# A change to a kernel

A Trainium2 kernel in Tile. Each change is traced through the code before it is run; then its result is given, and at the end why.

## The inputs

From the reference program:

~~~python
kernel_name = 'mk_xattn_seq_d4_seqx_r8_5ddc14'
~~~

The reference program's inputs, by name, type and shape:

~~~text
x: float32 [4, 256, 256]
ctx_2048: float32 [4, 256, 256]
mask_BxS2_bf1: bool [4, 256]
mask_BxS2_ik0: int32 [4, 256]
mask_Bx1xSxS2_ff0: float32 [4, 1, 256, 256]
L0_xattn_ln1_scale: float32 [256]
L0_xattn_ln1_offset: float32 [256]
L0_xattn_wq1: float32 [256, 2048]
L0_xattn_bq1: float32 [2048]
L0_xattn_wk1: float32 [256, 2048]
L0_xattn_bk1: float32 [2048]
L0_xattn_wv1: float32 [256, 2048]
L0_xattn_bv1: float32 [2048]
L0_xattn_wo1: float32 [2048, 256]
L0_xattn_bo1: float32 [256]
L0_xattn_bias_k1: float32 [1, 1, 16, 128]
L0_xattn_bias_v1: float32 [1, 1, 16, 128]
L0_xattn_ln2_scale: float32 [256]
L0_xattn_ln2_offset: float32 [256]
L0_xattn_wq2: float32 [256, 2048]
L0_xattn_bq2: float32 [2048]
L0_xattn_wk2: float32 [256, 2048]
L0_xattn_bk2: float32 [2048]
L0_xattn_wv2: float32 [256, 2048]
L0_xattn_bv2: float32 [2048]
L0_xattn_wo2: float32 [2048, 256]
L0_xattn_bo2: float32 [256]
L0_xattn_bias_k2: float32 [1, 1, 16, 128]
L0_xattn_bias_v2: float32 [1, 1, 16, 128]
L0_xattn_ln_mlp_scale: float32 [256]
L0_xattn_ln_mlp_offset: float32 [256]
L0_xattn_w_fc1: float32 [256, 1024]
L0_xattn_b_fc1: float32 [1024]
L0_xattn_w_fc2: float32 [1024, 256]
L0_xattn_b_fc2: float32 [256]
L1_xattn_ln1_w: float32 [256]
L1_xattn_ln1_b: float32 [256]
L1_xattn_q_w: float32 [256, 256]
L1_xattn_q_b: float32 [256]
L1_xattn_k_w: float32 [256, 256]
L1_xattn_k_b: float32 [256]
L1_xattn_v_w: float32 [256, 256]
L1_xattn_v_b: float32 [256]
L1_xattn_cproj_w: float32 [256, 256]
L1_xattn_cproj_b: float32 [256]
L1_xattn_ln2_w: float32 [256]
L1_xattn_ln2_b: float32 [256]
L1_xattn_fc_w: float32 [256, 1024]
L1_xattn_fc_b: float32 [1024]
L1_xattn_proj_w: float32 [1024, 256]
L1_xattn_proj_b: float32 [256]
L2_xattn_q_w: float32 [256, 256]
L2_xattn_q_b: float32 [256]
L2_xattn_kv_w: float32 [256, 512]
L2_xattn_kv_b: float32 [512]
L2_xattn_out_w: float32 [256, 256]
L2_xattn_out_b: float32 [256]
L2_xattn_postnorm_w: float32 [256]
L2_xattn_mlp_w1: float32 [256, 1024]
L2_xattn_mlp_b1: float32 [1024]
L2_xattn_mlp_w2: float32 [1024, 256]
L2_xattn_mlp_b2: float32 [256]
L3_xattn_Wq: float32 [256, 256]
L3_xattn_bq: float32 [256]
L3_xattn_Wk: float32 [256, 64]
L3_xattn_bk: float32 [64]
L3_xattn_Wv: float32 [256, 64]
L3_xattn_bv: float32 [64]
L3_xattn_Wo: float32 [256, 256]
L3_xattn_bo: float32 [256]
L3_xattn_gamma: float32 [256]
L3_xattn_beta: float32 [256]
~~~

## The kernel

This version passes the check below. Parts that the changes do not touch are left out, as marked.

~~~python
import math
from contextlib import ExitStack
import concourse.bass as bass
import concourse.tile as tile
from concourse import mybir
from concourse.masks import make_identity
from concourse._compat import with_exitstack
F32 = mybir.dt.float32
AF = mybir.ActivationFunctionType
ALU = mybir.AluOpType
AX = mybir.AxisListType
PSUM = bass.MemoryType.PSUM
P = 128
B, S, D = 4, 256, 256
NT = B * S // P
# ... lines 16 to 26 left out
_CS = {}
for _n, _r in _CS_PARTS:
    _CS[_n] = (sum(r for _, r in _CS_PARTS[: len(_CS)]), _r)
_CS_ROWS = sum(r for _, r in _CS_PARTS)
# ... lines 31 to 37 left out
_RB = {}
# ... lines 39 to 42 left out
def kernel_body(ctx: ExitStack, tc: tile.TileContext, a: dict, out: bass.AP):
    nc = tc.nc
    const = ctx.enter_context(tc.tile_pool(name="const", bufs=1))
    xp = ctx.enter_context(tc.tile_pool(name="xp", bufs=3))
    hp = ctx.enter_context(tc.tile_pool(name="hp", bufs=1))
    sm = ctx.enter_context(tc.tile_pool(name="sm", bufs=4))
# ... lines 49 to 71 left out
    X = xp.tile([P, NT, D], F32, tag="X", name="X0")
# ... lines 73 to 76 left out
    craw = xp.tile([P, NT, D], F32, tag="X", name="craw")
    for i in range(2):
        nc.scalar.dma_start(craw[:, 4 * i : 4 * i + 4, :], c_t[:, 4 * i : 4 * i + 4, :])
    def columns(rows, n, name):
        pt = bank("pj")
        nc.tensor.transpose(pt[:, :n], rows, ident[:n, :n])
        cols = const.tile([P, n], F32, tag=name, name=name)
# ... lines 84 to 86 left out
    for i in range(2):
        rows = sm.tile([_C0_ROWS, P], F32, tag="rows", name=f"rows{i}", bufs=2)
        nc.gpsimd.dma_start(rows, a[f"cols{i + 1}"])
        cols0.append(columns(rows, _C0_ROWS, f"cols0_{i}"))
    rows = sm.tile([_CS_ROWS + 2, P], F32, tag="rows", name="rows_s", bufs=2)
# ... lines 92 to 98 left out
    def col(name):
        at, n = _CS[name]
# ... lines 101 to 103 left out
    def row(name):
        at, n = _RB[name]
# ... lines 106 to 116 left out
    SHIFT, HIDDEN = (16, 0), (17, 1)
    def feature_major(src, dst, half, scale=None, offset=None):
# ... lines 119 to 133 left out
    def ln_stats(src, eps):
        mv = sm.tile([P, NT, 2], F32, tag="mv", name="mv")
        for tt in range(NT):
            st = sm.tile([P, nc.vector.BN_STATS_DIM], F32, tag="st", name="st")
# ... lines 138 to 143 left out
    def layer_norm_T(src, scale, offset):
        mv, rstd = ln_stats(src, eps5)
        hT = hp.tile([P, 2, NT * P], F32, tag="hT", name="hT")
        for half in range(2):
            xn = [l0.tile([P, D], F32, tag="xn", name="xn", bufs=6) for _ in range(4)]
            for i in range(4):
                tt = 4 * half + i
# ... lines 151 to 157 left out
        dst = xp.tile([P, NT, D], F32, tag="X", name=f"X_{name}")
        for tt in range(NT):
# ... lines 160 to 167 left out
    NG, HG = 4, 4
# ... lines 169 to 171 left out
    with tc.tile_pool(name="l0", bufs=2) as l0:
        for li in range(2):
            n = li + 1
            cols = cols0[li]
# ... lines 176 to 180 left out
            for hg in range(NG):
# ... lines 182 to 192 left out
                at = _C0["bias_v"] + hg * HG
# ... lines 194 to 198 left out
                for bp in range(2):
                    tok = slice(bp * 512, (bp + 1) * 512)
                    V = l0.tile([P, 4, 512], F32, tag="V", name="V")
                    for i in range(4):
                        pt = bank("pj")
                        at = (4 * bp + i) * P
                        for k in range(2):
                            nc.tensor.matmul(
                                pt, ctxT[:, k, at : at + P], wv[:, k, :], start=(k == 0), stop=(k == 1)
                            )
                        nc.vector.tensor_tensor(V[:, i, :], pt, bvb, ALU.add)
                    qT = l0.tile([P, HG, 512], F32, tag="qT", name="qT")
                    kT = l0.tile([P, HG, 2, S + 1], F32, tag="kT", name="kT")
                    for h in range(HG):
# ... lines 213 to 217 left out
                        nc.vector.tensor_scalar(
                            qT[:, h, :], pt, cols[:, _C0["bq"] + hh : _C0["bq"] + hh + 1], QS,
# ... lines 220 to 224 left out
                        nc.scalar.activation(
                            kT[:, h, :, :S], pt.rearrange("p (b s) -> p b s", b=2), AF.Identity,
                            bias=cols[:, _C0["bk"] + hh : _C0["bk"] + hh + 1],
                        )
                    for bb in range(2):
                        at = _C0["bias_k"] + hg * HG
                        nc.gpsimd.tensor_copy(kT[:, :, bb, S], cols[:, at : at + HG])
                    for bb in range(2):
                        b = 2 * bp + bb
                        E = []
                        for qt in range(2):
                            e = l0.tile([P, HG, S + 1], F32, tag="E", name="E", bufs=4)
                            nm = sm.tile([P, HG], F32, tag="nm", name="nm")
                            rs = sm.tile([P, HG], F32, tag="rs", name="rs")
                            for h in range(HG):
                                pt = bank("s")
                                at = bb * S + qt * P
                                nc.tensor.matmul(
                                    pt[:, : S + 1], qT[:, h, at : at + P], kT[:, h, bb, :],
                                    start=True, stop=True,
                                )
                                nc.vector.tensor_reduce(
                                    nm[:, h : h + 1], pt[:, : S + 1], AX.X, ALU.max, negate=True
                                )
                                nc.scalar.activation(
                                    e[:, h, :], pt[:, : S + 1], AF.Exp,
                                    bias=nm[:, h : h + 1], accum_out=rs[:, h : h + 1],
                                )
                            rinv = sm.tile([P, HG], F32, tag="rinv", name="rinv")
# ... lines 254 to 258 left out
                            E.append(e)
                        cT = l0.tile([P, HG, S], F32, tag="cT", name="cT")
                        for h in range(HG):
                            pt = bank("et")
                            for kc in range(2):
                                for qt in range(2):
                                    nc.tensor.transpose(
                                        pt[:, kc * S + qt * P : kc * S + (qt + 1) * P],
                                        E[qt][:, h, kc * P : (kc + 1) * P], ident,
                                    )
                            eT = l0.tile([P, 2, S], F32, tag="eT", name="eT", bufs=3)
                            evac(eT.rearrange("p k q -> p (k q)"), pt)
                            pt = bank("o")
                            for kc in range(2):
                                nc.tensor.matmul(
                                    pt[:, :S], V[:, 2 * bb + kc, h * P : (h + 1) * P], eT[:, kc, :],
                                    start=(kc == 0), stop=(kc == 1),
                                )
                            evac_plus(
                                cT[:, h, :], pt[:, :S],
                                cols[:, _C0["bias_v"] + hg * HG + h : _C0["bias_v"] + hg * HG + h + 1],
                            )
                        pt = bank("o")
                        for qt in range(2):
                            q = slice(qt * P, (qt + 1) * P)
                            for h in range(HG):
                                nc.tensor.matmul(
                                    pt[:, qt * D : (qt + 1) * D], cT[:, h, q], wo[:, h, :],
# ... lines 287 to 290 left out
            X = Xn
    late = ctx.enter_context(tc.tile_pool(name="late", bufs=1))
    def late_tile(shape, tag, dtype=F32):
        return late.tile(shape, dtype, tag=tag, name=tag)
# ... lines 295 to 300 left out
    te, ve, se, ge, dma = (Pinned(e) for e in (nc.tensor, nc.vector, nc.scalar, nc.gpsimd, nc.sync))
    def pe(out, lhsT, rhs, start, stop, **more):
        te.matmul(out, lhsT, rhs, start=start, stop=stop, **more)
    def turn(out, src):
        te.transpose(out, src, ident)
    EXP, GELU, GELU_TANH = 6, 10, 11
    class Ring:
        def __init__(self, tiles):
            self.free = [(0.0, i, t) for i, t in enumerate(tiles)]
            self.n = len(tiles)
        def when(self, n):
            return sorted(self.free)[n - 1][0] if len(self.free) >= n else None
        def take(self):
            self.free.sort()
            return self.free.pop(0)
        def give(self, item, when):
            self.free.append((when, item[1], item[2]))
    class Post:
        def __init__(self, engines, ns, run, table=None, gives=()):
            self.engines, self.us, self.run, self.table, self.gives = engines, ns / 1e3, run, table, gives
    class Task:
        def __init__(self, b, shape, us, run, after=(), takes=(), posts=(), gives=(), lag=0.0, pair=None):
            self.b, self.shape, self.us, self.run = b, shape, us, run
            self.after = [t for t in after if t is not None]
            self.takes, self.posts, self.gives = takes, posts, gives
            self.lag, self.pair = lag, pair
            self.done = self.level = None
            self.then = []
            for t in self.after:
                t.then.append(self)
            tasks.append(self)
    tasks = []
# ... lines 333 to 339 stand in the diff
            w.append(late_tile([P, 2, n], f"w{layer}{part}"))
            dma.dma_start(w[-1], a[name].rearrange("(k p) n -> p k n", p=P))
        return w
    w1 = load_w(1, *((f"L1_xattn_{k}_w", D) for k in ("q", "k", "v", "cproj")))
    mlp_w1 = late_tile([P, 2, 1024], "f1"), late_tile([P, 8, D], "f2")
    fetch_mlp(mlp_w1, "L1_xattn_fc_w", "L1_xattn_proj_w")
    w2 = load_w(2, ("L2_xattn_q_w", D), ("L2_k_w", D), ("L2_v_w", D), ("L2_xattn_out_w", D))
# ... lines 347 to 358 stand in the diff
    PLUS = ring_of(2, [P, S], "plus")
    PO = [Ring([None, None]) for _ in range(2)]
    v_holds = {}
    raws = {1: late_tile([P, S], "mraw1", mybir.dt.uint8), 2: late_tile([P, S], "mraw2", mybir.dt.int32)}
    def Xb(b):
        return X[:, 2 * b : 2 * b + 2, :]
    def copied(dst, src, n, gives=()):
        def run(e):
            ve.tensor_copy(dst(), src()) if e == "DVE" else se.copy(dst(), src())
        return Post(("DVE", "ACT"), 420 if n == 256 else 680, run, gives=gives)
    def affine(dst, src, scale, bias, gives=()):
        def run(e):
            if e == "DVE":
                if scale is not None and bias is not None:
                    ve.tensor_scalar(dst(), src(), scale, bias, ALU.mult, ALU.add)
                elif scale is not None:
                    ve.tensor_scalar(dst(), src(), scale, None, ALU.mult)
                else:
                    ve.tensor_scalar(dst(), src(), bias, None, ALU.add)
            elif bias is None:
                se.activation(dst(), src(), AF.Copy, scale=scale)
            else:
                se.activation(dst(), src(), AF.Identity, bias=bias, scale=1.0 if scale is None else scale)
        return Post(("DVE", "ACT"), 500, run, gives=gives)
    def plus_row_to(b, after, dst, name):
        def run(e):
            for i in range(2):
                ge.tensor_tensor(dst()[:, i, :], dst()[:, i, :], row(name), ALU.add)
        return Task(b, None, 0, None, after, posts=[Post(("POOL",), 1450, run)])
    def norm(b, after, src, eps, mean, st, take=()):
        def stats(e):
            mv = st["mv"] = sm.tile([P, 2, 2], F32, tag="mv2", name="mv2")
            v = st["v"] = sm.tile([P, 2], F32, tag="iv", name="iv")
            for i in range(2):
                if mean:
                    s = sm.tile([P, nc.vector.BN_STATS_DIM], F32, tag="st", name="st")
                    ve.bn_stats(s, src()[:, i, :])
                    ve.bn_aggr(mv[:, i, :], s)
                else:
                    ve.tensor_tensor_reduce(
                        st["xn"]()[:, i, :], src()[:, i, :], src()[:, i, :], 1.0, 0.0, ALU.mult, ALU.add,
                        accum_out=mv[:, i, 1:2],
                    )
            if mean:
                ve.tensor_scalar(v, mv[:, :, 1], eps, None, ALU.add)
            else:
                ve.tensor_scalar(v, mv[:, :, 1], 1.0 / D, eps, ALU.mult, ALU.add)
        def root(e):
            r = st["r"] = sm.tile([P, 2], F32, tag="ir", name="ir")
            se.activation(r, st["v"], AF.Ln)
            se.activation(r, r, AF.Exp, scale=-0.5)
        def apply(e):
            v, r, mv = st["v"], st["r"], st["mv"]
            h = sm.tile([P, 2], F32, tag="ih", name="ih")
            ve.tensor_tensor(h, v, r, ALU.mult)
            ve.tensor_tensor(h, h, r, ALU.mult)
            ve.tensor_scalar(h, h, -0.5, 1.5, ALU.mult, ALU.add)
            ve.tensor_tensor(r, r, h, ALU.mult)
            st["apply"](mv, r)
        def normal(mv, r):
            for i in range(2):
                to = st["xn"]()[:, i, :]
                if mean:
                    ve.tensor_scalar(to, src()[:, i, :], mv[:, i, 0:1], r[:, i : i + 1], ALU.subtract, ALU.mult)
                else:
                    ve.tensor_scalar(to, src()[:, i, :], r[:, i : i + 1], None, ALU.mult)
        st.setdefault("apply", normal)
        t = Task(b, None, 0, None, after, takes=take, posts=[Post(("DVE",), 1100, stats)])
        t = Task(b, None, 0, None, [t], posts=[Post(("ACT",), 450, root, EXP)])
        return Task(b, None, 0, None, [t], posts=[Post(("DVE",), 1200, apply)])
    def transposed(b, after, src, st, scale=None, offset=None, gives=()):
        u = {}
        def run():
            pt = u["pt"][2]
            for fc in range(2):
                for i in range(2):
                    turn(pt[:, fc * S + i * P : fc * S + (i + 1) * P], src()[:, i, fc * P : (fc + 1) * P])
        posts = []
        for fc in range(2):
# ... lines 438 to 441 left out
            give = [(PS, u, "pt")] if fc else []
            if scale is None:
                posts.append(copied(dst, part, 256, give))
            else:
                posts.append(
                    affine(dst, part, scale[:, fc : fc + 1], offset[:, fc : fc + 1] if offset is not None else None, give)
                )
        return Task(b, "full", 0.45, run, after, takes=[(PS, u, "pt"), (HTs, st, "hT")], posts=posts, gives=gives)
    shift_tiles = [[], []]
    for i in range(4):
        t = late_tile([P, 2, P], f"shift{i}")
        nc.gpsimd.memset(t, 0.0)
        nc.gpsimd.memset(t.rearrange("p a (s c) -> p a s c", c=32)[:, :, :, HIDDEN[i % 2]], -1.0)
        shift_tiles[i % 2].append(t)
    SHIFTS = [Ring(t) for t in shift_tiles]
    class Layer:
        def __init__(self, key, w, bq, bk, bv, scale, sources, given):
# ... lines 459 to 463 left out
            self.NCK = self.NK // P
            self.sel = sel8 if key == 3 else sel16
            nh = self.nh
            self.selq = late_tile([P, nh], f"selq{key}")
            nc.gpsimd.tensor_scalar(self.selq, self.sel, scale, None, ALU.mult)
            self.bqx = late_tile([P, 2, nh], f"bqx{key}")
            self.bkx = bk if key == 3 else late_tile([P, 2, 2], f"bkx{key}")
# ... lines 471 to 478 left out
            if key != 3:
# ... lines 480 to 485 left out
                raw = late_tile([P, B * S // P], f"hraw{key}", dtype=dtype)
                with nc.allow_non_contiguous_dma(reason="a mask, once"):
                    nc.gpsimd.dma_start(raw, mask.rearrange("o (c p) -> p (o c)", p=P))
                self.hide = late_tile([P, B * S // P], f"hide{key}")
                nc.gpsimd.tensor_scalar(self.hide, raw, 0.0, HIDE, ALU.is_equal, ALU.mult)
    def attention(L, b, after, hTs, dst, dst_after, weights_at):
        key, hd, nh, NK, NCK = L.key, L.hd, L.nh, L.NK, L.NCK
        st = {}
        n = D // hd if key != 3 else 8
# ... lines 495 to 498 left out
        if key == 3:
            def fetch(e):
                dma.dma_start(st["m"][2], L.given[b, 0].rearrange("(c p) s -> p c s", p=P))
            masks = Task(b, None, 0, None, after, takes=[(M3, st, "m")], posts=[Post(("SP",), 100, fetch)], lag=4.0)
        else:
            def fetch(e):
                ge.dma_start(raws[key], L.given[0][:, b * S : (b + 1) * S].to_broadcast([P, S]))
            def hidden(e):
                ge.tensor_scalar(st["hide_r"][2], raws[key], 0.0, HIDE, ALU.is_equal, ALU.mult)
            t = Task(b, None, 0, None, after, takes=[(HIDES, st, "hide_r")], posts=[Post(("POOL",), 700, fetch)], lag=3.0)
            masks = Task(b, None, 0, None, [t], posts=[Post(("POOL",), 1000, hidden)])
        def queries(t, after, q):
# ... lines 511 to 514 left out
            posts = [
                affine(
                    lambda g=g: q["qm"]()[:, g, :], lambda: u["pt"][2][:, :S], L.selq[:, g : g + 1],
                    L.bqx[:, t, g : g + 1], [(PS, u, "pt")] if g == nh - 1 else [],
# ... lines 519 to 521 left out
            takes = [(PS, u, "pt"), (QK, q, "qk")] + ([(OT, st, "oT")] if t == 0 else [])
            return Task(b, "full", 0.86, run, after, takes=takes, posts=posts)
        def keys(t, after, q, give):
# ... lines 525 to 532 left out
            gives = [(PS, u, "pt")]
            if key == 3:
                posts = [affine(lambda: q["kx"](), lambda: u["pt"][2][:, :S], None, L.bkx[:, t : t + 1], gives)]
                return Task(b, "full", 0.86, run, after, takes=[(PS, u, "pt")], posts=posts)
            pl, posts, ready = {}, [], []
            for g in range(2):
                def plus(e, g=g):
                    ge.tensor_scalar(
# ... lines 541 to 547 left out
                last = t == 1 and g == 1
                ready.append(
                    Task(
                        b, None, 0, None, [masks], takes=[(PLUS, pl, g)], posts=[Post(("POOL",), 560, plus)],
                        gives=[(HIDES, st, "hide_r")] if last else [],
                    )
                )
                posts.append(Post(("DVE",), 480, add, gives=[(PLUS, pl, g)] + (gives if key == 1 and g else [])))
                if key == 2:
                    posts.append(
                        affine(
                            lambda g=g: q["kx"]()[:, g, S:], lambda: u["pt"][2][:, S : 2 * S], sel16[:, g : g + 1],
                            L.bkx[:, t, g : g + 1], gives if g else [],
                        )
                    )
            return Task(
                b, "full", 0.86 * len(L.sources), run, after + ready, takes=[(PS, u, "pt")], posts=posts, gives=give
            )
        def values(si, after, give):
            u = {}
            def fill(e):
                V = st[f"V{si}"][2]
                if v_holds.get(st[f"V{si}"][1]) == (key == 3):
                    return
                v_holds[st[f"V{si}"][1]] = key == 3
                ge.memset(V, 0.0 if key == 3 else 1.0)
                if key == 3:
                    ge.memset(V[:, :, 16 : 16 + 32 * n].rearrange("p j (v c) -> p j v c", c=32)[:, :, :, 8:16], 1.0)
# ... lines 576 to 582 left out
            def add(e, j):
                ve.tensor_tensor(
                    st[f"V{si}"][2][:, j, 16 : 16 + 32 * n].rearrange("p (v c) -> p v c", c=32)[:, :, :hd],
# ... lines 586 to 588 left out
            t = Task(b, None, 0, None, after, takes=[(VV, st, f"V{si}")], posts=[Post(("POOL",), 600, fill)])
            posts = [
                Post(("DVE",), 430, lambda e, j=j: add(e, j), gives=[(PS, u, "pt")] if j else []) for j in range(2)
            ]
            us = 1.73 if key != 3 else 0.6
            return Task(b, "full", us, run, [t], takes=[(PS, u, "pt")], posts=posts, gives=give)
        qs, ks = [], []
        for t in range(2):
            q = {"shift": {}}
            q["qm"] = lambda q=q: q["qk"][2][:, : nh * S].rearrange("p (g s) -> p g s", g=nh)
            if key == 3:
                q["kx"] = lambda q=q: q["qk"][2][:, nh * S : nh * S + S]
            else:
                q["kx"] = lambda q=q: q["qk"][2][:, nh * S : nh * S + 2 * NK].rearrange("p (g s) -> p g s", g=2)
            qs.append(q)
        from_hT = []
        ready = []
        for t in range(2):
            tq = queries(t, after, qs[t])
            tk = keys(t, [tq], qs[t], [])
            from_hT += [tq, tk]
            ready.append([tq, tk])
        vs = [values(si, after, []) for si in range(len(L.sources))]
        from_hT += vs
        Task(b, None, 0, None, from_hT, gives=[(HTs, hTs, "hT")])
        def ending(u, t, V_task):
            w = {}
            def turns():
# ... lines 617 to 620 left out
            def quotients(e):
                pt, xo = w["pt"][2], w["xo"][2]
                rs = sm.tile([P, 2, 2, 8], F32, tag="rs3", name="rs3")
                for r in range(2):
# ... lines 625 to 634 left out
                    else:
                        m = pt.rearrange("p (a r s c) -> p a r s c", a=2, r=2, c=32)[:, :, r, :, :]
                        ve.reciprocal(rs[:, :, r, :4], m[:, :, :, 16 * (1 - r)])
                        ve.tensor_tensor(
                            xo.rearrange("p a (s r d) -> p a r s d", r=2, d=16)[:, :, r],
                            m[:, :, :, 16 * r : 16 * r + 16],
                            rs[:, :, r, :4].rearrange("p a (s o) -> p a s o", o=1).to_broadcast([P, 2, 4, 16]),
                            ALU.mult,
# ... lines 643 to 649 stand in the diff
                    turn(w["p2"][2][:, qt * P : (qt + 1) * P], w["xo"][2][:, qt, :])
            return Task(
                b, "full", 0.25, back, [t1], takes=[(PS, w, "p2")], gives=[(XO, w, "xo")],
                posts=[copied(lambda: st["oT"][2][:, t, :], lambda: w["p2"][2][:, :S], 256, [(PS, w, "p2")])],
            )
        def saved(u):
            return copied(
                lambda: u["c"][2].rearrange("p r q -> p (r q)"), lambda: u["po"][2], 512,
                [(PS, u, "po"), (PO[key == 3], u, "pm")],
            )
        def unit8(t, q):
# ... lines 661 to 667 stand in the diff
                        for qt in range(2):
                            for i in range(2):
                                r = slice(64 * pair + 32 * i, 64 * pair + 32 * i + 32)
                                pe(
                                    v[i][2][:, qt * S : (qt + 1) * S],
                                    q["qm"]()[r, j, qt * P : (qt + 1) * P], q["kx"]()[r, :], True, True,
                                )
                            yield
                    def least(e, i, v=v):
                        v["nm", i] = sm.tile([P, 2], F32, tag="nm3", name="nm3", bufs=6)
                        for qt in range(2):
                            ve.tensor_tensor_reduce(
# ... lines 680 to 698 stand in the diff
                                to = v["eq", i][2][:, qt, :]
                                se.activation(to, to, AF.Exp, bias=v["nm", i][:, qt : qt + 1], scale=-1.0)
                        def turns(i=i, v=v):
                            for kc in range(2):
                                for qt in range(2):
                                    turn(
                                        v["t", i][2][:, kc * S + qt * P : kc * S + (qt + 1) * P],
                                        v["eq", i][2][:, qt, kc * P : (kc + 1) * P],
                                    )
                        tx = Task(b, None, 0, None, [ts], posts=[Post(("ACT",), 1000, exps, EXP)])
# ... lines 709 to 718 stand in the diff
                                gives=[(EQ, v, ("eq", i))],
                            )
                        )
                def weighted(j=j):
                    r, j2 = divmod(j, 2)
                    for kc in range(2):
                        for s in range(4):
# ... lines 726 to 739 stand in the diff
        def unit16(t, q):
            u = {"e": {}}
            per = 512 // NK
# ... lines 743 to 748 stand in the diff
                        def maxima(g=g, q0=q0, pair=pair, v=v):
                            for a in range(per):
                                for i in range(2):
                                    r = slice(64 * pair + 32 * i, 64 * pair + 32 * i + 32)
                                    pe(
                                        v[i][2][:, a * NK : (a + 1) * NK],
                                        q["qm"]()[r, g, (q0 + a) * P : (q0 + a + 1) * P], q["kx"]()[r, g, :], True, True,
                                    )
                                yield
                        def most(e, i, g=g, q0=q0, pair=pair, v=v):
                            rows = q["shift"][g][2].rearrange("p a (s c) -> p a s c", c=32)[:, :, :, SHIFT[g]]
                            ve.tensor_reduce(
# ... lines 761 to 771 stand in the diff
                                ],
                            )
                        )
                v = {}
                def turns(g=g, v=v):
                    for qt in range(2):
                        turn(v["pt"][2][:, qt * P : (qt + 1) * P], q["shift"][g][2][:, qt, :])
                def shift(e, g=g, v=v):
                    ve.tensor_tensor(q["qx"][2][:, g, :], q["qm"]()[:, g, :], v["pt"][2][:, :S], ALU.add)
# ... lines 781 to 793 stand in the diff
                        for g in range(2):
                            for i in range(2):
                                r = slice(64 * pair + 32 * i, 64 * pair + 32 * i + 32)
                                pe(
                                    v[i][2][:, g * S : (g + 1) * S], q["kx"]()[r, g, kc * P : (kc + 1) * P],
                                    q["qx"][2][r, g, :], True, True,
                                )
                            yield
# ... lines 802 to 820 stand in the diff
                    for g in range(2):
                        for s in range(4):
# ... lines 823 to 838 stand in the diff
            return ending(u, t, V_tasks[-1])
        ends = [(unit8 if key == 3 else unit16)(t, qs[t]) for t in range(2)]
        w = {}
        def project():
            for qt in range(2):
                for k in range(2):
                    pe(
                        w["pt"][2][:, qt * D : (qt + 1) * D], st["oT"][2][:, k, qt * P : (qt + 1) * P], L.w[3][:, k, :],
# ... lines 847 to 850 left out
            ve.tensor_tensor(to, w["pt"][2].rearrange("p (i d) -> p i d", i=2), base, ALU.add)
        return Task(
            b, "full", 1.73, project, ends + dst_after, takes=[(PS, w, "pt")] + weights_at,
            posts=[Post(("DVE",), 690, add, gives=[(PS, w, "pt")])], gives=[(OT, st, "oT")],
        )
    layers = {
        1: Layer(
            1, w1, col("L1_xattn_q_b"), col("L1_xattn_k_b"), row("L1_xattn_v_b"), 0.25, [ctxT],
# ... lines 859 to 869 left out
    def mlp(b, kind, after, st):
        f, b1, table, func, out_row, scale, offset = {
            0: (mlp_w0, col("L0_xattn_b_fc1"), GELU, AF.Gelu, "L0_xattn_b_fc2",
                col("L0_xattn_ln_mlp_scale"), col("L0_xattn_ln_mlp_offset")),
            1: (mlp_w1, col("L1_xattn_fc_b"), GELU_TANH, AF.Gelu_apprx_tanh, "L1_xattn_proj_b",
                col("L1_xattn_ln2_w"), col("L1_xattn_ln2_b")),
            2: (mlp_w2, col("L2_xattn_mlp_b1"), GELU_TANH, AF.Gelu_apprx_tanh, "L2_xattn_mlp_b2",
                col("L2_xattn_postnorm_w"), None),
        }[kind]
# ... lines 879 to 885 stand in the diff
        ups = []
        for half in range(2):
            u = {}
            def up(half=half, u=u):
                for j in range(4):
# ... lines 891 to 896 left out
            def act(e, j, half=half, u=u):
                m = 4 * half + j
                se.activation(
                    st["fT"][2][:, m, :], u[j // 2][2][:, j % 2 * S : (j % 2 + 1) * S], func, bias=b1[:, m : m + 1]
                )
            ups.append(
                Task(
                    b, "full", 3.45, up, [tt] + ups, takes=[(PS, u, 0), (PS, u, 1)],
                    posts=[
                        Post(
                            ("ACT",), 475, lambda e, j=j, act=act: act(e, j), table,
                            [(PS, u, j // 2)] if j % 2 else [],
# ... lines 909 to 911 left out
                    gives=[(HTs, st, "hT")] if half else [],
# ... lines 913 to 916 left out
        for i in range(2):
            u = {}
            def down(i=i, u=u):
                for m in range(8):
                    pe(u["pt"][2][:, :D], st["fT"][2][:, m, i * P : (i + 1) * P], f[1][:, m, :], m == 0, m == 7)
            def add(e, i=i, u=u):
                to = Xb(b)[:, i, :]
                ve.tensor_tensor(to, u["pt"][2][:, :D], to, ALU.add)
            downs.append(
# ... lines 926 to 932 stand in the diff
    out_t = out.rearrange("b (c p) d -> p b c d", p=P)
    def closing(b, after):
        st = {"xn": None}
        def apply(mv, r):
            for i in range(2):
                y = Xb(b)[:, i, :]
                ve.scalar_tensor_tensor(y, y, mv[:, i, 0:1], row("L3_xattn_gamma"), ALU.subtract, ALU.mult)
                ve.scalar_tensor_tensor(y, y, r[:, i : i + 1], row("L3_xattn_beta"), ALU.mult, ALU.add)
                dma.dma_start(out_t[:, b, i, :], y)
        st["apply"] = apply
        norm(b, after, lambda: Xb(b), 1e-6, True, st)
    mlp_w2 = []
    def fetch_w2(e):
        mlp_w2.extend([mw.tile([P, 2, 1024], F32, tag="f1", name="f1"), mw.tile([P, 8, D], F32, tag="f2", name="f2")])
# ... lines 947 to 961 stand in the diff
    tw2 = Task(0, None, 0, None, [t for d in at0 for t in d], posts=[Post(("SP",), 100, fetch_w2)], lag=12.0)
    for b in range(B):
        st = {}
        st["xn"] = lambda st=st: st["x"][2]
        tn = norm(b, at0[b], lambda b=b: Xb(b), 1e-5, True, st, [(EQ, st, "x")])
        tp = plus_row_to(b, [tn], lambda b=b: Xb(b), "L1_xattn_cproj_b")
        tt = transposed(
# ... lines 969 to 982 stand in the diff
        st = {}
        tt = transposed(b, m2, lambda b=b: Xb(b), st)
        tp = plus_row_to(b, [tt], lambda b=b: Xb(b), "L3_xattn_bo")
        to = attention(layers[3], b, [tt, tw3], st, lambda b=b: (Xb(b), Xb(b)), [tp], [])
        closing(b, [to])
    for t in reversed(tasks):
        t.level = t.us + sum(p.us for p in t.posts) + t.lag + 0.25 + max((n.level for n in t.then), default=0.0)
    clock = {"PE": 0.0, "DVE": 0.0, "ACT": 0.0, "POOL": 0.0, "SP": 0.0}
    table, shape, held = None, None, False
    TURN, LATE, NEAR, SOLO, TABLE, STAGGER = 0.2, 0.2, 0.06, 0.45, 2.66, 40.0
    todo = set(tasks)
    order = {t: i for i, t in enumerate(tasks)}
    count = {t: len(t.after) for t in tasks}
    open_ = [t for t in tasks if not t.after]
    def rank(t):
        return t.level - STAGGER * t.b
    def earliest(t):
        when = max([d.done + NEAR for d in t.after], default=0.0)
        need = {}
        for r, _, _ in t.takes:
# ... lines 1003 to 1008 left out
        if held and any(p.table not in (None, table) for p in t.posts):
            return None
        return when
    def emit(group, start):
        nonlocal table, shape, held
        for t in group:
            for r, h, k in t.takes:
                h[k] = r.take()
        end = start
        if group[0].shape:
            end = start + max(t.us for t in group)
            clock["PE"], shape = end, group[0].shape
            if group[0].shape == "rows":
# ... lines 1022 to 1028 left out
            end += LATE
        queue = [(t, p) for t in group for p in t.posts]
        queue.sort(key=lambda tp: tp[0].posts.index(tp[1]))
        for t in group:
            t.done = end
        for t, p in queue:
            def ends(e):
                more = TABLE if e == "ACT" and p.table not in (None, table) else 0.0
                return max(clock[e], end) + more + p.us
# ... lines 1038 to 1044 left out
            clock[e] = done
            p.run(e)
            t.done = max(t.done, done)
            for r, h, k in p.gives:
                r.give(h[k], done)
        for t in group:
            t.done += t.lag
            for r, h, k in t.gives:
                r.give(h[k], max(clock["PE"], t.done if not t.shape else 0.0))
            held = getattr(t, "holds", held) if hasattr(t, "holds") else held
            open_.remove(t)
            for n in t.then:
                count[n] -= 1
                if not count[n]:
                    open_.append(n)
    while open_:
        found = [(t, earliest(t)) for t in open_]
        found = [(t, w) for t, w in found if w is not None]
        assert found, [(t.b, t.shape, t.level) for t in open_]
        best = None
        products = []
        for t, w in found:
            if not t.shape:
                continue
            start = max(w, clock["PE"] + (TURN if t.shape != shape else 0.0))
            cost = start + (TABLE / 2 if any(p.table not in (None, table) for p in t.posts) else 0.0)
            if t.shape != "rows":
                products.append((cost, start, [t]))
                continue
            for o, v in found:
                if o.shape != "rows" or o.pair == t.pair or (o.pair < t.pair):
                    continue
                need = {}
                for r, _, _ in (*t.takes, *o.takes):
                    need[r] = need.get(r, 0) + 1
                when = [r.when(n) for r, n in need.items()]
                if None in when:
                    continue
                both = max([start, v, *when])
                more = TABLE / 2 if any(p.table not in (None, table) for p in o.posts) else 0.0
                products.append((both + max(more, cost - start), both, [t, o]))
# ... lines 1086 to 1094 stand in the diff
        else:
            emit(best[2], best[1])
_DIRECT = [
    "L0_xattn_wq1", "L0_xattn_wk1", "L0_xattn_wv1", "L0_xattn_wo1",
    "L0_xattn_wq2", "L0_xattn_wk2", "L0_xattn_wv2", "L0_xattn_wo2",
    "L0_xattn_w_fc1", "L0_xattn_w_fc2",
# ... lines 1101 to 1103 left out
    "L3_xattn_Wq", "L3_xattn_Wk", "L3_xattn_Wv", "L3_xattn_Wo", "L3_xattn_bk",
]
def kernel(**inputs):
# ... lines 1107 to 1122 left out
    for i in (1, 2):
        parts = [f"bq{i}", f"bk{i}", f"bias_k{i}", f"bias_v{i}", f"ln{i}_scale", f"ln{i}_offset"]
        given[f"cols{i}"] = _np.concatenate([v[f"L0_xattn_{p}"].reshape(-1, 128) for p in parts])
# ... lines 1126 to 1130 left out
    for name, x in given.items():
        x = _np.ascontiguousarray(x)
        arrays[f"in_{name}_dram"] = x
        aps[name] = nc.dram_tensor(
            f"in_{name}_dram", x.shape, _mybir.dt.from_np(x.dtype), kind="ExternalInput"
        ).ap()
    o = nc.dram_tensor("out_0_dram", (B, S, D), F32, kind="ExternalOutput").ap()
# ... lines 1138 to 1141 left out
~~~

## The check

Each version is built for the chip and then run in the instruction-level simulator with its race detector on. The run must end, and the outputs must be finite and agree with the reference within bounds. A version can fail by a data race, a semaphore race, a deadlock, NaN or inf, wrong values, a read of memory that it has not written, or a refusal by the build. The simulator fills memory that was never written with NaN and refuses most reads of bytes that still belong to an earlier tile. Tile gives a tile its slot at its first write; tiles of one tag take their slots in the order in which the code first writes them, while other ready work may be reordered; a deadlock over slots is found when the kernel is built.

## Change 1, to the kernel above

~~~diff
--- before.py
+++ after.py
@@ -333,7 +333,6 @@
     PS = Ring([bank(t) for t in ("pj", "s", "et", "o") for _ in range(2)])
     HT = hp.tile([P, 4, 2, S], F32, tag="hT", name="HT")
     HTs = Ring([HT[:, i] for i in range(4)])
-    FT = Ring([xp.tile([P, 8, S], F32, tag="X", name=f"fT{i}") for i in range(2)])
     def load_w(layer, *names):
         w = []
         for part, (name, n) in zip("qkvo", names):
@@ -347,12 +346,12 @@
     def ring_of(n, shape, tag):
         return Ring([late_tile(shape, f"{tag}{i}") for i in range(n)])
     QK = ring_of(4, [P, 1536], "qk")
-    VV = ring_of(4, [P, 2, 16 * 32 + 16], "V")
-    EE = ring_of(3, [P, 4, 2, S], "e")
-    QX = ring_of(3, [P, 2, S], "qx")
-    EQ = ring_of(4, [P, 2, S], "eq")
+    VV = ring_of(3, [P, 2, 16 * 32 + 16], "V")
+    EE = Ring(
+        [late_tile([P, 8, S], f"e{i}") for i in range(3)] + [xp.tile([P, 8, S], F32, tag="X", name=f"e{i}") for i in (3, 4)]
+    )
+    EQ = ring_of(8, [P, 2, S], "eq")
     OT = ring_of(3, [P, 2, S], "oT")
-    CC = ring_of(1, [P, 2, S], "c")
     XO = ring_of(1, [P, 2, P], "xo")
     M3 = ring_of(2, [P, 2, S], "m3")
     HIDES = ring_of(1, [P, S], "hide_r")
@@ -643,7 +642,7 @@
                         )
             t1 = Task(
                 b, "full", 0.5, turns, [V_task], takes=[(PS, w, "pt"), (XO, w, "xo")],
-                posts=[Post(("DVE",), 900, quotients, gives=[(PS, w, "pt")])], gives=[(CC, u, "c")],
+                posts=[Post(("DVE",), 900, quotients, gives=[(PS, w, "pt")])], gives=[(EQ, u, "c")],
             )
             def back():
                 for qt in range(2):
@@ -661,7 +660,11 @@
             u = {}
             S_tasks, V_tasks = [], []
             for j in range(4):
-                turned = []
+                turned, Ss = [], []
+                grab = Task(
+                    b, None, 0, None, S_tasks or ready[t] + [masks],
+                    takes=[(EE, u, j)] + ([(PO[1], u, "pm"), (PS, u, "po")] if j == 0 else []),
+                )
                 for pair in range(2):
                     v = {}
                     def scores(j=j, pair=pair, v=v):
@@ -680,19 +683,15 @@
                                 v["eq", i][2][:, qt, :], v[i][2][:, qt * S : (qt + 1) * S], st["m"][2][:, qt, :],
                                 -1.0, BIG, ALU.add, ALU.min, accum_out=v["nm", i][:, qt : qt + 1],
                             )
-                    last = t == 1 and j == 3 and pair == 1
                     takes = [(PS, v, 0), (PS, v, 1), (EQ, v, ("eq", 0)), (EQ, v, ("eq", 1))]
-                    if j == 0 and pair == 0:
-                        takes += [(PO[1], u, "pm"), (PS, u, "po")]
                     ts = Task(
-                        b, "rows", 0.9, scores, ready[t] + [masks] + S_tasks[-1:], takes=takes, pair=pair,
+                        b, "rows", 0.9, scores, [grab], takes=takes, pair=pair,
                         posts=[
                             Post(("DVE",), 980, lambda e, i=i, least=least: least(e, i), gives=[(PS, v, i)])
                             for i in range(2)
                         ],
-                        gives=([(QK, q, "qk")] if j == 3 and pair == 1 else []) + ([(M3, st, "m")] if last else []),
-                    )
-                    S_tasks.append(ts)
+                    )
+                    Ss.append(ts)
                     for i in range(2):
                         def exps(e, i=i, v=v):
                             for qt in range(2):
@@ -709,10 +708,10 @@
                         s = 2 * pair + i
                         turned.append(
                             Task(
-                                b, "full", 0.48, turns, [tx] + turned[:1], takes=[(PS, v, ("t", i))] + ([(EE, u, j)] if not turned else []),
+                                b, "full", 0.48, turns, [tx], takes=[(PS, v, ("t", i))],
                                 posts=[
                                     copied(
-                                        lambda j=j, s=s: u[j][2][:, s, :, :].rearrange("p k q -> p (k q)"),
+                                        lambda j=j, s=s: u[j][2][:, 2 * s : 2 * s + 2, :].rearrange("p k q -> p (k q)"),
                                         lambda i=i, v=v: v["t", i][2], 512, [(PS, v, ("t", i))],
                                     )
                                 ],
@@ -726,14 +725,16 @@
                             at = 16 + 32 * (4 * t + s) - 16 * j2
                             pe(
                                 u["po"][2][32 * s : 32 * s + 32, r * S : (r + 1) * S],
-                                st["V0"][2][:, kc, at : at + 32], u[j][2][:, s, kc, :],
+                                st["V0"][2][:, kc, at : at + 32], u[j][2][:, 2 * s + kc, :],
                                 j == 0 and kc == 0, j2 == 1 and kc == 1, skip_group_check=True,
                             )
+                S_tasks = Ss
                 V_tasks.append(
                     Task(
-                        b, "cols", 0.86, weighted, turned + vs + V_tasks[-1:], takes=[(CC, u, "c")] if j == 3 else [],
+                        b, "cols", 0.86, weighted, turned + vs + V_tasks[-1:], takes=[(EQ, u, "c")] if j == 3 else [],
                         posts=[saved(u)] if j == 3 else [],
-                        gives=[(EE, u, j)] + ([(VV, st, "V0")] if t == 1 and j == 3 else []),
+                        gives=[(EE, u, j)] + ([(QK, q, "qk")] if j == 3 else [])
+                        + ([(M3, st, "m"), (VV, st, "V0")] if t == 1 and j == 3 else []),
                     )
                 )
             return ending(u, t, V_tasks[-1])
@@ -743,6 +744,7 @@
             shifted = []
             for g in range(2):
                 Ms = []
+                grab = Task(b, None, 0, None, ready[t], takes=[(SHIFTS[g], q["shift"], g)])
                 for q0 in range(0, 2, per):
                     for pair in range(2):
                         v = {}
@@ -761,11 +763,10 @@
                                 rows[:, q0 : q0 + per, 2 * pair + i], v[i][2].rearrange("p (a k) -> p a k", a=per),
                                 AX.X, ALU.max, negate=True,
                             )
-                        first = not Ms
                         Ms.append(
                             Task(
-                                b, "rows", 0.9, maxima, ready[t] + Ms[:1], pair=pair,
-                                takes=[(PS, v, 0), (PS, v, 1)] + ([(SHIFTS[g], q["shift"], g)] if first else []),
+                                b, "rows", 0.9, maxima, [grab], pair=pair,
+                                takes=[(PS, v, 0), (PS, v, 1)],
                                 posts=[
                                     Post(("DVE",), 690, lambda e, i=i, most=most: most(e, i), gives=[(PS, v, i)])
                                     for i in range(2)
@@ -781,13 +782,17 @@
                 shifted.append(
                     Task(
                         b, "full", 0.25, turns, Ms + shifted[-1:],
-                        takes=[(PS, v, "pt")] + ([(QX, q, "qx")] if g == 0 else []),
+                        takes=[(PS, v, "pt")] + ([(EQ, q, "qx")] if g == 0 else []),
                         posts=[Post(("DVE",), 430, shift, gives=[(PS, v, "pt")])], gives=[(SHIFTS[g], q["shift"], g)],
                     )
                 )
             V_tasks = []
             for kc in range(NCK):
                 Ws = []
+                grab = Task(
+                    b, None, 0, None, shifted,
+                    takes=[(EE, u["e"], kc)] + ([(PO[0], u, "pm"), (PS, u, "po")] if kc == 0 else []),
+                )
                 for pair in range(2):
                     v = {}
                     def weights(kc=kc, pair=pair, v=v):
@@ -802,19 +807,15 @@
                     def exps(e, i, kc=kc, pair=pair, v=v):
                         bias = L.hide[:, 2 * b + kc : 2 * b + kc + 1] if kc < 2 else 0.0
                         se.activation(
-                            u["e"][kc][2][:, 2 * pair + i, :, :].rearrange("p g q -> p (g q)"), v[i][2], AF.Exp, bias=bias
+                            u["e"][kc][2][:, 4 * pair + 2 * i : 4 * pair + 2 * i + 2, :].rearrange("p g q -> p (g q)"), v[i][2], AF.Exp, bias=bias
                         )
-                    end = kc == NCK - 1 and pair == 1
                     Ws.append(
                         Task(
-                            b, "rows", 0.9, weights, shifted + Ws, pair=pair,
-                            takes=[(PS, v, 0), (PS, v, 1)] + ([(EE, u["e"], kc)] if pair == 0 else [])
-                            + ([(PO[0], u, "pm"), (PS, u, "po")] if kc == 0 and pair == 0 else []),
+                            b, "rows", 0.9, weights, [grab], pair=pair, takes=[(PS, v, 0), (PS, v, 1)],
                             posts=[
                                 Post(("ACT",), 660, lambda e, i=i, exps=exps: exps(e, i), EXP, gives=[(PS, v, i)])
                                 for i in range(2)
                             ],
-                            gives=[(QX, q, "qx"), (QK, q, "qk")] if end else [],
                         )
                     )
                 def weighted(kc=kc):
@@ -823,16 +824,16 @@
                             at = 16 + 32 * (8 * t + 2 * s + g) - 16 * g
                             pe(
                                 u["po"][2][32 * s : 32 * s + 32, g * S : (g + 1) * S],
-                                st[f"V{kc // 2}"][2][:, kc % 2, at : at + 32], u["e"][kc][2][:, s, g, :],
+                                st[f"V{kc // 2}"][2][:, kc % 2, at : at + 32], u["e"][kc][2][:, 2 * s + g, :],
                                 kc == 0 and g == 0, kc == NCK - 1, skip_group_check=True,
                             )
                 last = kc == NCK - 1
                 V_tasks.append(
                     Task(
                         b, "cols", 0.86, weighted, Ws + [vs[kc // 2]] + V_tasks[-1:],
-                        takes=[(CC, u, "c")] if last else [],
+                        takes=[(EQ, u, "c")] if last else [],
                         posts=[saved(u)] if last else [],
-                        gives=[(EE, u["e"], kc)]
+                        gives=[(EE, u["e"], kc)] + ([(EQ, q, "qx"), (QK, q, "qk")] if last else [])
                         + ([(VV, st, f"V{kc // 2}")] if t == 1 and kc % 2 == 1 else []),
                     )
                 )
@@ -879,7 +880,7 @@
         st["xn"] = lambda: st["fT"][2][:, 0:2, :]
         src = (lambda: Xb(b)) if kind < 2 else (lambda: st["fT"][2][:, 2:4, :])
         tn = norm(
-            b, after, src, 1e-5 if kind < 2 else 1e-6, kind < 2, st, [(FT, st, "fT")] if kind < 2 else []
+            b, after, src, 1e-5 if kind < 2 else 1e-6, kind < 2, st, [(EE, st, "fT")] if kind < 2 else []
         )
         tp = plus_row_to(b, [tn], lambda: Xb(b), out_row)
         tt = transposed(b, [tn], st["xn"], st, scale, offset)
@@ -926,7 +927,7 @@
                 Task(
                     b, "full", 3.45, down, [ups[-1], tp] + downs, takes=[(PS, u, "pt")],
                     posts=[Post(("DVE",), 430, add, gives=[(PS, u, "pt")])],
-                    gives=[(FT, st, "fT")] if i else [],
+                    gives=[(EE, st, "fT")] if i else [],
                 )
             )
         return downs
@@ -947,15 +948,11 @@
         for t, n in zip(mlp_w2, ("L2_xattn_mlp_w1", "L2_xattn_mlp_w2")):
             dma.dma_start(t, a[n].rearrange("(k p) n -> p k n", p=P))
     w3k = late_tile([P, 2, 8, 4, 8], "w3k")
-    def fetch_w3(e):
-        w3 = [w1[0], w1[1][:, :, :64], w1[2][:, :, :64], w1[3]]
-        for t, n in zip(w3, ("Wq", "Wk", "Wv", "Wo")):
-            dma.dma_start(t, a[f"L3_xattn_{n}"].rearrange("(k p) n -> p k n", p=P))
-        layers[3].w = [w3[0], w3k.rearrange("p k v g d -> p k (v g d)"), w3[2], w3[3]]
+    w3 = load_w(3, ("L3_xattn_Wq", D), ("L3_xattn_Wk", 64), ("L3_xattn_Wv", 64), ("L3_xattn_Wo", D))
     def spread_w3(e):
         for k in range(2):
             for g in range(4):
-                ge.tensor_copy(w3k[:, k, :, g, :], w1[1][:, k, :64].rearrange("p (v d) -> p v d", d=8))
+                ge.tensor_copy(w3k[:, k, :, g, :], w3[1][:, k, :].rearrange("p (v d) -> p v d", d=8))
     at0, at1 = [], []
     for b in range(B):
         at0.append(mlp(b, 0, [], {}))
@@ -969,14 +966,14 @@
             b, [tn], st["xn"], st, col("L1_xattn_ln1_w"), col("L1_xattn_ln1_b"), gives=[(EQ, st, "x")]
         )
         at1.append(attention(layers[1], b, [tt], st, lambda b=b: (Xb(b), Xb(b)), [tp], []))
-    tw3 = Task(0, None, 0, None, at1, posts=[Post(("SP",), 100, fetch_w3)], lag=5.0)
-    tw3 = Task(0, None, 0, None, [tw3], posts=[Post(("POOL",), 2000, spread_w3)])
+    layers[3].w = [w3[0], w3k.rearrange("p k v g d -> p k (v g d)"), w3[2], w3[3]]
+    tw3 = Task(0, None, 0, None, at0[0], posts=[Post(("POOL",), 2000, spread_w3)])
     for b in range(B):
         m1 = mlp(b, 1, [at1[b]], {})
         st, s2 = {}, {}
         tt = transposed(b, m1, lambda b=b: Xb(b), st)
         to = attention(
-            layers[2], b, [tt], st, lambda b=b, s2=s2: (Xb(b), s2["fT"][2][:, 2:4, :]), m1, [(FT, s2, "fT")]
+            layers[2], b, [tt], st, lambda b=b, s2=s2: (Xb(b), s2["fT"][2][:, 2:4, :]), m1, [(EE, s2, "fT")]
         )
         ty = plus_row_to(b, [to], lambda s2=s2: s2["fT"][2][:, 2:4, :], "L2_xattn_out_b")
         m2 = mlp(b, 2, [ty, tw2], s2)
@@ -1086,9 +1083,9 @@
             products.append((cost + SOLO, start, [t]))
         if products:
             least = min(p[0] for p in products)
-            close = [p for p in products if p[0] <= least + 0.15]
+            close = [p for p in products if p[0] <= least + 0.25]
             best = max(close, key=lambda p: (max(rank(t) for t in p[2]), -p[0]))
-        others = [(w, -rank(t), order[t], t) for t, w in found if not t.shape]
+        others = [(max(w, clock["PE"]), -rank(t), order[t], t) for t, w in found if not t.shape]
         if others and (best is None or min(others)[0] <= best[1]):
             w, _, _, t = min(others)
             emit([t], max(w, 0.0))
~~~

### Trace

1. The hunks in the diff's order, with no judgement.
   - Ring `FT` goes, so its two `xp` tiles of tag "X" go.
   - `VV` goes from 4 tiles to 3. `EE` becomes three `late` tiles plus two `xp` tiles of tag "X", all `[P, 8, S]`. `QX` and `CC` go. `EQ` goes from 4 to 8.
   - `ending` gives `c` back to `EQ`.
   - `unit8`: a `grab` task takes `EE`, `PO[1]` and `PS`. The `EE` indices are flattened, and the gives of `QK` and `M3` move to `weighted`.
   - `unit16`: `grab` tasks take `SHIFTS` and `EE`/`PO[0]`/`PS`. `qx` comes from `EQ`, and the gives of `qx` and `QK` move to the last `weighted`.
   - `mlp` takes and gives `EE` for `fT`.
   - `fetch_w3` goes. `w3 = load_w(3, ...)` uses pool `late`, and `spread_w3` reads `w3[1]`.
   - `tw3` now follows `at0[0]`, and `layers[3].w` is set while the code is traced.
   - Layer 2's `s2` takes `EE`. The near-tie window grows from 0.15 to 0.25, and non-PE tasks are ordered by `max(w, clock["PE"])`.

2. The `xp` tag "X" has `bufs=3`. The tiles are X0, craw, two `X_{name}` tiles and then two more, as before. Each is 8*256*4 = 8192 bytes.
   - By order of first write, X0, craw and the first output take the three slots. The second output reuses the slot of X0 or craw, and the two late ones reuse the other of these and the slot of the first output.
   - The final `X` stays live in its own slot. The two new tiles replace `fT0` and `fT1` one for one, so no extra slot is demanded.

3. Indices of the flattened `EE`. The old index `[s, kc]` in `[4, 2]` is plane 2s+kc.
   - `unit8` writes `2 * s : 2 * s + 2` and reads `2 * s + kc`. For s=0 the planes are 0 and 1, for s=3 they are 6 and 7.
   - `unit16` writes `4 * pair + 2 * i : 4 * pair + 2 * i + 2`, which equals 2s with s = 2*pair+i, and reads `2 * s + g`. For pair=1, i=1 the planes are 6 and 7. Writer and reader agree.
   - `mlp` indexes `st["fT"][2][:, m, :]` with m from 0 to 7, within 8 planes.

4. `EQ` tiles are `[P, 2, S]`. `c` is used through `u["c"][2].rearrange("p r q -> p (r q)")`, three dimensions as in `CC`. `qx` is used as `q["qx"][2][:, g, :]` with g of 0 or 1, the old `QX` shape. Both fit.

5. Does the moved give of `QK` release it too early? It now goes back at the last `weighted`, after all rows tasks. That is later than before, and since every reader is traced before the give, Tile orders the reuse of the bytes by its own dependencies.

6. Can the host-side rings starve, tripping `assert found`? Five `EE` items serve up to four MLP batches, and layer 2 takes several per unit.
   - MLP items come back at the last `down`. `unit16`'s items come back at each `weighted`.
   - The grabs of different kc come after `shifted` alone, so where their rings give them the same time the choice rests on `rank`. An earlier kc has the larger `level` through the `V_tasks` chain.
   - Lines 1003 to 1008 of `earliest` are left out, so this cannot be fully run by hand. No starvation is shown by the printed lines.

7. Space. Freed: one `VV` tile 2*528*4 = 4224, `QX` 6144, `CC` 2048, in all 12416 bytes. Added: `EQ` 4*2048 = 8192, and `w3` tiles 2048 + 512 + 512 + 2048 = 5120 by shape, in all 13312. Growth is at most 896 bytes per partition, and the total cannot be formed from the printed lines.

8. The names of the new `w3` tiles. `load_w` runs `for part, (name, n) in zip("qkvo", names)` and `late_tile([P, 2, n], f"w{layer}{part}")`. With layer=3 the tags are:
   - "w3q", `[P, 2, 256]`
   - "w3k", `[P, 2, 64]`
   - "w3v", `[P, 2, 64]`
   - "w3o", `[P, 2, 256]`

   The line just above, kept from before, is `w3k = late_tile([P, 2, 8, 4, 8], "w3k")`. Does the tag "w3k" name two tiles? `late_tile` returns `late.tile(shape, dtype, tag=tag, name=tag)`, so both carry tag "w3k". Pool `late` has `bufs=1`, so the tag has one slot, sized to the larger, 2048 bytes.

9. Who gets the slot first? The slot goes at the first write, not at the `tile()` call.
   - The spread tile is created first but nothing writes it there.
   - `load_w` issues `dma.dma_start(w[-1], ...)` at once, so the raw key tile, `w3[1]`, is the first written and holds the only slot.
   - The spread tile's first write is in `spread_w3`, run later from task `tw3`.

10. First trip of `spread_w3`, k=0, g=0: `ge.tensor_copy(w3k[:, 0, :, 0, :], w3[1][:, 0, :]...)`. Its output needs the slot of tag "w3k", so the raw tile must have been released. The release depends on every accessor of the raw tile, and this copy reads it, as do the other seven (the last is k=1, g=3). So the copy waits for a release that waits for the copy itself.

11. Does an ordering escape this? The raw tile cannot be released before its readers, and each of its readers writes the spread tile. No reordering of ready work breaks a cycle inside one instruction. Before the change the raw keys were in `w1[1]`, whose tag is "w1k", so "w3k" had one tile. The cycle is new and holds on every schedule.

12. Remaining places. `layers[3].w` is set before layer 3's attention is traced, and `tw3` precedes its products through `[tt, tw3]`, so the spread keys would be written before use. The tie-window and `others` changes reorder the emission.

13. Weighing: the ring question of step 6 is merely open, and space grows little. The shared tag "w3k" with one slot is certain. The forecast is a slot deadlock found when the kernel is built: the spread copy can never get its destination while its source holds that slot.

Verdict before the run: it deadlocks (chance of passing: 3 in 100).

### Result

The version deadlocked.

~~~text
DeadlockException: Deadlock detected!
Tile w3k_4725 (needed by I-4949, InstTensorCopy from kernel.py::300) is waiting for a slot of tag 'w3k' (without tag= or offset=, a tile's tag is its name) of pool 'late' (bufs=1); all of that tag's slots are held by w3k_4728.
If the tiles on a line above must be live at the same time, raise bufs= for their tag or give some of them another tag.
  line 1135, in kernel: with _tile.TileContext(nc) as tc:
~~~

## Trying a fix

Steps 8 to 10 found this fault. The message's w3k_4725 is the spread tile that the InstTensorCopy I-4949 writes, and w3k_4728 is the raw key tile from `load_w(3, ...)`, holding the one slot of tag 'w3k' in pool 'late' (bufs=1). The two need separate tags.

~~~diff
--- before.py
+++ after.py
@@ -948,5 +948,5 @@
         for t, n in zip(mlp_w2, ("L2_xattn_mlp_w1", "L2_xattn_mlp_w2")):
             dma.dma_start(t, a[n].rearrange("(k p) n -> p k n", p=P))
-    w3k = late_tile([P, 2, 8, 4, 8], "w3k")
+    w3k = late_tile([P, 2, 8, 4, 8], "w3ks")
     w3 = load_w(3, ("L3_xattn_Wq", D), ("L3_xattn_Wk", 64), ("L3_xattn_Wv", 64), ("L3_xattn_Wo", D))
     def spread_w3(e):
~~~

With tag "w3ks" the spread tile has a slot of its own, so the copy can write while the raw keys stay live. The new slot adds 512 bytes per partition, since the shared slot was sized to 2048 and the raw tile alone needs 512. Growth over the earlier kernel is then the 896 bytes of step 7. The risks left are an overfull SBUF, a starved host-side ring, and a second slot deadlock over tag "X"; none is shown by printed lines. Chance of passing: 77 in 100.

The patched version passed the check.

The run confirms that separate tags clear the slot deadlock, and that the feared overfull SBUF, starved ring and second deadlock over tag "X" do not occur; the patched version was not run on a chip. The patch cures the fault for the check. It adds no order and keeps the whole change, at the price of 512 bytes per partition. The printed lines show no other doubled tag to mend.

## Why change 1 failed

What decides the case is that a tag in a pool with `bufs=1`, whose tiles pass no `bufs=` of their own, has one slot, which the first tile written holds until its last use is done. Here every reader of the raw tile is a copy in `spread_w3` that writes the spread tile, so the first copy needs the slot that its own source holds. The count of slots comes from the code, and the wait for a slot from the message. Before the change the raw keys lay in `w1[1]`, under another tag, so "w3k" named a single tile.

On a chip. The build stops while the instructions are being ordered, so no program exists and nothing reaches a chip.

The trace in hindsight. The forecast was right, and steps 8 to 10 decided it. Step 10's eight copies (two k, four g) hold. Recounted, step 7's 12416 bytes freed and 13312 added hold, and 896 is a sound upper bound. In the failing version the raw key tile shares the 2048-byte slot that "w3k" already had, so growth there is 384 by shape. In the patched version it is 896, and that fits. Step 6 rested on left-out lines of `earliest`; the patched version passed, so its `assert found` did not trip. Step 2's slot order rested partly on left-out lines as well, and the passing run shows no deadlock over tag "X".

To carry over. When a change loads through a helper that forms tile tags from its arguments, expand every generated tag and compare it with the tags already in that pool. In a pool with `bufs=1`, two tiles under one tag that pass no `bufs=` of their own deadlock if the tile written first has a use that cannot come before the first write of the other. An instruction that reads the one and makes the first write of the other is such a use.
